# A change to a kernel

A Trainium2 kernel in raw Bass. Each change is traced through the code before it is run; then its result is given, and at the end why.

## The inputs

From the reference program:

~~~python
kernel_name = 'mk_decoder_postln_d1_seqx_r4_e58c83'
~~~

The reference program's inputs, by name, type and shape:

~~~text
x: float32 [4, 512, 512]
ctx_2048: float32 [4, 1601, 512]
mask_BxS2_bk0: bool [4, 1601]
L0_attn_Wq: float32 [512, 512]
L0_attn_Wk: float32 [512, 512]
L0_attn_Wv: float32 [512, 512]
L0_attn_Wo: float32 [512, 512]
L0_ffn_gate_w: float32 [16, 512]
L0_ffn_expert_bias: float32 [16]
L0_ffn_w_gate: float32 [16, 256, 512]
L0_ffn_w_up: float32 [16, 256, 512]
L0_ffn_w_down: float32 [16, 512, 256]
L0_ffn_sw_gate: float32 [256, 512]
L0_ffn_sw_up: float32 [256, 512]
L0_ffn_sw_down: float32 [512, 256]
~~~

## The kernel

This version passes the check below. Parts that the changes do not touch are left out, as marked.

~~~python
from contextlib import ExitStack
import numpy as np
import concourse.bass as bass
from concourse import mybir
F32 = mybir.dt.float32
F32R = mybir.dt.float32r
BF16 = mybir.dt.bfloat16
U8 = mybir.dt.uint8
U32 = mybir.dt.uint32
I32 = mybir.dt.int32
ALU = mybir.AluOpType
ACT = mybir.ActivationFunctionType
AX = mybir.AxisListType.X
P = 128
B, T, D = 4, 512, 512
NH, HD = 16, 32
M = 1601
E, I, TOPK = 16, 256, 4
EPS = 1e-5
MASKED = -1e30
TT = T // P
NT = B * TT
DC = D // P
IC = I // P
HG = NH * HD // P
GH = NH // HG
QK = 2 * GH * HD
GW = QK + GH * HD
# ... lines 29 to 33 left out
WE = 2 * DC * I + IC * D
# ... lines 35 to 37 left out
def self_attention(nc, sem, rows, xT, x, wqkvT, woT, rope, gather_x1):
    with ExitStack() as ctx:
        def sb(name, shape, dt=F32):
            return ctx.enter_context(nc.sbuf_tensor(name, shape, dt))
        x_raw = sb("x_raw", [P, DC, T])
        x_sp = sb("x_sp", [P, 2, DC, T], F32R)
        wqkv = sb("wqkv", [P, 2, DC, HG * GW], F32R)
        wo = sb("wo", [P, 2, HG, D], F32R)
        cos_t = sb("cos_t", [P, TT, GW - QK])
        sin_t = sb("sin_t", [P, TT, GW - QK])
# ... lines 48 to 53 left out
        p_t = sb("p_t", [P, GH, TT * (TT + 1) // 2 * P])
# ... lines 55 to 57 left out
        o_sp = sb("o_sp", [P, 2, HG, T], F32R)
# ... lines 59 to 61 left out
        mask_qk = sb("mask_qk", [P, P], BF16)
        mask_kq = sb("mask_kq", [P, P], BF16)
        ones = sb("ones", [P, HD])
        proj_ps = ctx.enter_context(nc.psum_tensor("proj_ps", [P, 4, 512], F32))
# ... lines 66 to 73 stand in the diff
        projected, roped = sem("projected"), sem("roped")
        v_copied = sem("v_copied")
        q_hi, q_lo, k_hi, k_lo = sem("q_hi"), sem("q_lo"), sem("k_hi"), sem("k_lo")
        turned, q_stacked, k_stacked = sem("turned"), sem("q_stacked"), sem("k_stacked")
        scored, maxed, max_hi, max_lo = sem("scored"), sem("maxed"), sem("max_hi"), sem("max_lo")
        max_turned = sem("max_turned")
        max_stacked_a, max_stacked_v = sem("max_stacked_a"), sem("max_stacked_v")
        scored_t, exped, summed = sem("scored_t"), sem("exped"), sem("summed")
        den_inv, o_scaled, o_hi, o_lo = sem("den_inv"), sem("o_scaled"), sem("o_hi"), sem("o_lo")
        out_proj, res_added = sem("out_proj"), sem("res_added")
# ... lines 84 to 133 stand in the diff
                nc.gpsimd.memset(ident_b[:, :], 1.0).then_inc(const_pool, 1)
                nc.gpsimd.memset(mask_qk[:, :], 0.0).then_inc(const_pool, 1)
                nc.gpsimd.memset(mask_kq[:, :], 0.0).then_inc(const_pool, 1)
                nc.gpsimd.memset(ones[:, :], 1.0).then_inc(const_pool, 1)
                pool.wait_ge(const_pool, 5)
                for m in (ident_f, ident_b):
                    nc.gpsimd.affine_select(out=m[:, :], in_=m[:, :], compare_op=ALU.is_equal, fill=0.0,
                                            base=0, pattern=[[-1, P]], channel_multiplier=1).then_inc(const_pool, 1)
                nc.gpsimd.affine_select(out=mask_qk[:, :], in_=mask_qk[:, :], compare_op=ALU.is_ge, fill=MASKED,
# ... lines 143 to 152 stand in the diff
                    nc.gpsimd.tensor_tensor(lo, src, hi.bitcast(F32), ALU.subtract).then_inc(q_lo, 1)
                def lo_out(g, hg):
                    pool.wait_ge(o_hi, g + 1)
                    nc.gpsimd.tensor_tensor(o_sp[:, 1, hg, :], o_f[:, :], o_sp[:, 0, hg, :].bitcast(F32),
# ... lines 157 to 180 stand in the diff
                    act.wait_ge(roped, g * 6 + 3)
                    act.wait_ge(turned, g * 2 * GH)
                    src, two_hi, _, _ = split_places(0)
                    nc.scalar.activation(two_hi, twice(src), ACT.Copy).then_inc(q_hi, 1)
                def hi_out(g, hg):
                    act.wait_ge(o_scaled, g + 1)
                    if hg == 0:
                        act.wait_ge(out_proj, g)
                    nc.scalar.activation(o_sp[:, 0, hg, :], o_f[:, :], ACT.Copy).then_inc(o_hi, 1)
                def group(b, hg, first, last):
                    g = b * HG + hg
                    act.wait_ge(scored_t, g * GH * TT)
                    for h in range(GH):
# ... lines 194 to 201 stand in the diff
                                             ACT.Copy).then_inc(max_stacked_a, 1)
                    act.wait_ge(summed, g)
                    for kc in range(TT):
                        w = T - kc * P
                        for h in range(GH):
                            n = kc * GH + h
                            act.wait_ge(scored_t, g * GH * TT + n + 1)
# ... lines 209 to 242 stand in the diff
                        nc.vector.tensor_tensor(qk_cos[:, s, :, :], proj_ps[:, :, part], cos_t[:, :, :],
                                                ALU.mult).then_inc(roped, 1)
                        swapped = proj_ps[:, :, part].rearrange("p t (n two) -> p t n two", two=2)[:, :, :, ::-1]
                        nc.vector.tensor_tensor(qk_sin[:, s, :, :].rearrange("p t (n two) -> p t n two", two=2),
                                                swapped, sin_t[:, :, :].rearrange("p t (n two) -> p t n two", two=2),
                                                ALU.mult).then_inc(roped, 1)
                        dve.wait_ge(roped, g * 6 + 3 * s + 2)
                        nc.vector.tensor_tensor(qk_cos[:, s, :, :], qk_cos[:, s, :, :], qk_sin[:, s, :, :],
                                                ALU.add).then_inc(roped, 1)
                    dve.wait_ge(roped, g * 6 + 6)
                    dve.wait_ge(turned, g * 2 * GH)
                    src, two_hi, hi, lo = split_places(1)
                    nc.vector.tensor_copy(two_hi, twice(src)).then_inc(k_hi, 1)
                    dve.wait_ge(k_hi, g + 1)
                    nc.vector.tensor_tensor(lo, src, hi.bitcast(F32), ALU.subtract).then_inc(k_lo, 1)
                sums_t = qk_sin[:, 0, :, :].rearrange("p t (n j) -> p (t n) j", j=HD)
                inv_t = qk_sin[:, 1, 0, 0:T // HD]
                def invert_sums(g, part):
                    if part == 0:
                        dve.wait_ge(summed, g + 1)
                        nc.vector.transpose(sums_t, den_ps[:, :].rearrange("p (n j) -> p n j", j=HD)
                                            ).then_inc(den_inv, 1)
                    elif part == 1:
                        dve.wait_ge(den_inv, g * 3 + 1)
                        nc.vector.reciprocal(inv_t, sums_t[:, :, 0]).then_inc(den_inv, 1)
                    elif part == 2:
                        dve.wait_ge(o_lo, g)
                        dve.wait_ge(den_inv, g * 3 + 2)
                        nc.vector.transpose(o_f[:, :].rearrange("p (n j) -> p n j", j=HD),
                                            inv_t.unsqueeze(2).broadcast_to([P, T // HD, HD])).then_inc(den_inv, 1)
                def finish_out(g):
# ... lines 274 to 279 stand in the diff
                        nc.vector.tensor_tensor(row, (o_ps, den_ps)[tt % 2][:, :], row, ALU.add
                                                ).then_inc(res_added, 1)
                        dve.wait_ge(res_added, b * TT + tt + 1)
                        gather_x1(b * TT + tt)
                def group(b, hg, first, last):
                    g = b * HG + hg
                    dve.wait_ge(scored_t, g * GH * TT)
                    for h in range(GH):
                        dve.wait_ge(turned, g * 2 * GH + 2 * h + 2)
                        nc.vector.tensor_copy(k_st[0:3 * HD, h, :], proj_ps[0:3 * HD, (2 * h + 1) % 4, :]
                                              ).then_inc(k_stacked, 1)
                    for qt in range(TT):
                        for h in range(GH):
# ... lines 293 to 298 left out
                            if n % 2 == 1 and n < 2 * GH and not first:
                                if n // 2 < 3:
                                    invert_sums(g - 1, n // 2)
                                elif n // 2 == 3:
                                    finish_out(g - 1)
# ... lines 304 to 308 left out
                    nc.vector.scalar_tensor_tensor(neg_max[:, :, :, 1], row_max[:, :, :], -1.0,
                                                   neg_max[:, :, :, 0].bitcast(F32), ALU.mult, ALU.subtract
                                                   ).then_inc(max_lo, 1)
                    if hg == 0 and not first:
                        add_residual(b - 1)
                    dve.wait_ge(max_turned, g + 1)
                    for h in range(1, GH, 2):
                        nc.vector.tensor_copy(q_st[3 * HD:P, h, :], den_ps[32 * h:32 * h + 32, :]
# ... lines 317 to 336 stand in the diff
                                              start=(c == 0 and n == 0), stop=(c == DC - 1 and n == 2))
                        if c == DC - 1 and n == 2:
# ... lines 339 to 344 stand in the diff
                        for c in range(HG):
                            for n, (os, ws) in enumerate(PASSES):
                                mm = nc.tensor.matmul((o_ps, den_ps)[tt % 2][:, :], o_sp[:, os, c, tt * P:(tt + 1) * P],
                                                      wo[:, ws, c, :], start=(c == 0 and n == 0),
                                                      stop=(c == HG - 1 and n == 2))
                        mm.then_inc(out_proj, 1)
                def scores(g, qt, half):
                    w = (qt + 1) * P
                    for h in range(2 * half, 2 * half + 2):
                        n = qt * GH + h
                        if qt == 0:
                            pe.wait_ge(q_stacked, g * GH + h + 1)
                            pe.wait_ge(k_stacked, g * GH + h + 1)
# ... lines 358 to 380 left out
                def values(g, hg, kc):
                    pe.wait_ge(exped, g * GH * TT + (kc + 1) * GH)
                    for h in range(GH):
                        nc.tensor.matmul(o_ps[h * HD:(h + 1) * HD, kc * P:T], v[:, hg % 2, kc, h * HD:(h + 1) * HD],
                                         p_t[:, h, p_at[kc]:p_at[kc] + T - kc * P],
                                         start=(kc == 0), stop=(kc == TT - 1))
                def weight_sums(g, kc):
                    for h in range(GH):
                        mm = nc.tensor.matmul(den_ps[h * HD:(h + 1) * HD, kc * P:T], ones[:, :],
                                              p_t[:, h, p_at[kc]:p_at[kc] + T - kc * P],
                                              start=(kc == 0), stop=(kc == TT - 1))
                    return mm
                def group(b, hg, first, last):
                    g = b * HG + hg
                    pe.wait_ge(q_lo, g + 1)
                    pe.wait_ge(roped, g * 6 + 5)
                    pe.wait_ge(v_copied, g + 1)
                    for n in range(2 * GH):
# ... lines 399 to 401 left out
                        if n >= 4:
                            pe.wait_ge(k_stacked if s else q_stacked, g * GH + h - 1)
                        for tt in range(TT):
                            mm = nc.tensor.transpose(proj_ps[0:3 * HD, n % 4, tt * P:(tt + 1) * P].bitcast(F32R),
# ... lines 406 to 424 stand in the diff
                    pe.wait_ge(o_scaled, g)
                    for qt in range(TT):
                        mm = nc.tensor.transpose(den_ps[:, qt * P:(qt + 1) * P].bitcast(F32R),
# ... lines 428 to 438 stand in the diff
                        values(g, hg, kc - 1)
                        scores_t(g, kc, 1)
                        weight_sums(g, kc - 1)
# ... lines 442 to 451 stand in the diff
    eps = ctx.enter_context(nc.sbuf_tensor(name + "_eps", [P, 1], F32))
    rstd = ctx.enter_context(nc.sbuf_tensor(name + "_rstd", [P, NT], F32))
    half_v = ctx.enter_context(nc.sbuf_tensor(name + "_half_v", [P, NT], F32))
    eps_set, gathered, aggregated = sem(name + "_eps_set"), sem(name + "_gathered"), sem(name + "_aggregated")
    rooted, inverted, normed = sem(name + "_rooted"), sem(name + "_inverted"), sem(name + "_normed")
    shifted = sem(name + "_shifted") if by_scalar else None
    def gather(t):
        nc.vector.bn_stats(stats[:, t, :], rows[:, t, :]).then_inc(gathered, 1)
# ... lines 460 to 465 left out
    def root(act, b):
        mine = slice(b * TT, b * TT + TT)
# ... lines 468 to 470 left out
    def normalise(dve, b):
        mine = slice(b * TT, b * TT + TT)
# ... lines 473 to 488 left out
        for t in range(b * TT, b * TT + TT):
            nc.vector.tensor_scalar(rows[:, t, :], rows[:, t, :], mean_var[:, t, 0:1], rstd[:, t:t + 1],
                                    ALU.subtract, ALU.mult).then_inc(normed, 1)
    def root_and_scale(act, b):
        root(act, b)
        act.wait_ge(shifted, b + 1)
        for t in range(b * TT, b * TT + TT):
            nc.scalar.activation(rows[:, t, :], rows[:, t, :], ACT.Identity, bias=half_v[:, t:t + 1],
                                 scale=rstd[:, t:t + 1]).then_inc(normed, 1)
    return gather, aggregate, root_and_scale if by_scalar else root, normalise, normed
def cross_attention(nc, sem, rows, x1_norm, ctxT, ctx_rows, mask, gather_x2):
    with ExitStack() as ctx:
        def sb(name, shape, dt=F32):
            return ctx.enter_context(nc.sbuf_tensor(name, shape, dt))
        _, aggregate, root, normalise, normed = x1_norm
# ... lines 504 to 506 left out
        cr = sb("cr", [P, 2, MC, D], F32R)
# ... lines 508 to 521 left out
        raw_in = [sem(f"c_raw_in{slot}") for slot in range(RING)]
# ... lines 523 to 530 left out
        SCALE = float(D) ** -0.5
        GR = M // D
        row_groups = [(c, min(c + GR, MC - 1)) for c in range(0, MC - 1, GR)] + [(MC - 1, MC)]
        LOADS = DC + len(row_groups)
        TG = [(c, min(c + 4, MC)) for c in range(0, MC, 4)]
        NG = len(TG)
        assert LOADS % RING == 0 and NG == 4 and LOADS == DC + 5 and TT == DC
        LATE_NORMS = {1: 2, TT + 1: 3}
        turns = [("x", t) for t in range(TT)]
        for t in range(NT):
            turns += [("w", t, i) for i in range(NG)]
# ... lines 542 to 544 left out
        def places(n):
# ... lines 546 to 549 left out
            return (raw[0:k, n % RING, 0:(c1 - c0) * D],
# ... lines 551 to 555 left out
        def turned_place(what):
            bank = turn_ps[:, place_in_turns[what] % 2, :]
            if what[0] == "x":
                cols = slice(what[1] % TT * P, (what[1] % TT + 1) * P)
# ... lines 560 to 564 left out
        with nc.Block() as block:
            @block.sync
            def _(sp):
                def load(b, n):
                    dst = places(n)[0]
                    if n < DC:
                        sp.dma_start(dst, ctxT[b, :, n, :]).then_inc(raw_in[n % RING], 16)
                    elif n < LOADS - 1:
                        c0, c1 = row_groups[n - DC]
                        sp.dma_start(dst.rearrange("p (c d) -> p c d", d=D),
# ... lines 575 to 585 left out
                for b in range(1, B):
# ... lines 587 to 593 left out
            def _(pool):
# ... lines 595 to 601 left out
                def set_bias(b):
# ... lines 603 to 605 left out
                    nc.gpsimd.tensor_scalar(mask_bias[:, b % 2, :], mask_u8[:, :], 1.0, -MASKED, ALU.subtract,
                                            ALU.mult).then_inc(bias_set, 1)
                set_bias(0)
                for b in range(1, B):
                    set_bias(b)
            @block.scalar
            def _(act):
                def hi_context(b, n):
# ... lines 614 to 618 left out
                    src, hi, _ = places(n)
                    nc.scalar.activation(hi, src, ACT.Copy).then_inc(raw_hi, 1)
                def hi_turned(what):
# ... lines 622 to 624 left out
                    elif what[1] >= TT:
                        act.wait_ge(scored, what[1] - TT + 1)
                    src, hi, _ = turned_place(what)
                    nc.scalar.activation(hi, src, ACT.Copy).then_inc(hi_done, 1)
                def exponentials(n):
                    qt = n % TT
                    act.wait_ge(maxed, n * 2 + 2)
                    if n >= 1:
                        act.wait_ge(turned, place_in_turns["w", n - 1, NG - 1] + 1)
# ... lines 634 to 636 left out
                def tile(n):
# ... lines 638 to 653 left out
                    if qt == TT - 2 and b + 1 < B:
# ... lines 655 to 657 left out
                    if qt == TT - 2 and b + 1 < B:
# ... lines 659 to 667 left out
                for b in range(1, B):
# ... lines 669 to 673 left out
            def _(dve):
                def lo_context(b, n):
                    src, hi, lo = places(n)
                    dve.wait_ge(raw_hi, b * LOADS + n + 1)
                    nc.vector.tensor_tensor(lo, src, hi.bitcast(F32), ALU.subtract).then_inc(raw_lo, 1)
                def lo_turned(what):
                    dve.wait_ge(hi_done, place_in_turns[what] + 1)
                    src, hi, lo = turned_place(what)
                    nc.vector.tensor_tensor(lo, src, hi.bitcast(F32), ALU.subtract).then_inc(lo_done, 1)
# ... lines 683 to 710 left out
                def write(n):
                    dve.wait_ge(inverted, n * 3 + 3)
                    dve.wait_ge(read_out, n + 1)
                    row = rows[:, n, :]
# ... lines 715 to 718 left out
                def tile(n):
# ... lines 720 to 740 left out
                    if qt == TT - 3 and b + 1 < B:
                        find_any(b + 1)
                    if qt == TT - 2 and b + 1 < B:
# ... lines 744 to 762 left out
                for b in range(1, B):
# ... lines 764 to 770 left out
            def _(pe):
                def turn(what):
# ... lines 773 to 775 left out
                    if what[0] == "x":
                        t = what[1]
                        pe.wait_ge(normed, t + 1)
                        for c in range(DC):
                            mm = nc.tensor.transpose(turn_ps[:, k % 2, c * P:(c + 1) * P],
                                                     rows[:, t, c * P:(c + 1) * P], ident[:, :])
# ... lines 782 to 815 left out
                def read(n, first, last):
# ... lines 817 to 819 left out
                    for c in range(first, last):
# ... lines 821 to 827 left out
                    if last == MC:
# ... lines 829 to 839 left out
                for i, (c0, c1) in enumerate(TG):
                    read(NT - 1, c0, c1)
                    if i + 2 < NG:
                        turn(("w", NT - 1, i + 2))
def route(nc, sem, rows, x2_norm, gate_wT, expert_bias, x2_rows, plan, load_shared, hi_shared):
    slot_of, weight_of, token_at, expert_at = plan
    _, x2_aggregate, x2_root, x2_normalise, x2_normed = x2_norm
    with ExitStack() as ctx:
        def sb(name, shape, dt=F32):
            return ctx.enter_context(nc.sbuf_tensor(name, shape, dt))
        MARKS = 4
        N_TILES = T * B // SLOTS
# ... lines 852 to 867 left out
        assert 2 ** 4 == E
        scan = sb("scan", [P, 2, E // 2 + E])
        place = sb("place", [P, NT, E])
# ... lines 871 to 881 left out
        earlier = sb("earlier", [P, P], BF16)
# ... lines 883 to 900 left out
        with nc.Block() as block:
            @block.sync
            def _(sp):
# ... lines 904 to 907 left out
                for b in range(B):
                    sp.wait_ge(x2_normed, b * TT + TT)
                    sp.dma_start(x2_rows[b * T:(b + 1) * T, :].rearrange("(t p) d -> p t d", p=P),
                                 rows[:, b * TT:(b + 1) * TT, :]).then_inc(x2_out, 16)
                sp.wait_ge(x2_out, B * 16)
            @block.gpsimd
            def _(pool):
# ... lines 915 to 928 left out
            def _(act):
                for b in range(B):
                    x2_root(act, b)
                act.wait_ge(gate_in, 32)
                nc.scalar.activation(gw_sp[:, 0, :, :], gw[:, :, :], ACT.Copy).then_inc(gw_hi, 1)
                def hi_x2(b):
                    if b >= 2:
                        act.wait_ge(logits, b - 1)
                    for c in range(DC):
                        act.wait_ge(turned, b * DC + c + 1)
                        nc.scalar.activation(x2_t[:, b % 2, 0, c, :], turn_ps[:, c, :], ACT.Copy).then_inc(x2_hi, 1)
                hi_x2(0)
                for b in range(B):
                    if b + 1 < B:
# ... lines 943 to 946 left out
                    nc.scalar.activation(logits_t[:, :], logit_ps[:, :], ACT.Copy).then_inc(logits_out, 1)
# ... lines 948 to 952 left out
                for t in range(NT):
# ... lines 954 to 956 left out
                    nc.scalar.activation(col_hot[:, t % MARKS, :, :], col_one[:, t % MARKS, :, :], ACT.Copy,
                                         scale=token_id[:, t:t + 1]).then_inc(col_set, 1)
                act.wait_ge(placed, NT)
                nc.scalar.activation(token_at[:, :], token_ps[:, 0:2 * TILES], ACT.Copy)
            @block.vector
            def _(dve):
# ... lines 963 to 966 left out
                def choose():
                    dve.wait_ge(scored, B)
# ... lines 969 to 990 left out
                    assert n_step[0] == N_COUNTED
# ... lines 992 to 1004 left out
                def lay_out():
# ... lines 1006 to 1027 left out
                    stepped(nc.vector.scalar_tensor_tensor(place[:, :, :],
# ... lines 1029 to 1033 left out
                    for j in range(TOPK):
                        stepped(nc.vector.tensor_tensor(picked[:, j, :, :], hit[:, j, :, :], place[:, :, :], ALU.mult))
# ... lines 1036 to 1055 left out
                for b in range(B):
# ... lines 1057 to 1059 left out
                nc.vector.tensor_tensor(gw_sp[:, 1, :, :], gw[:, :, :], gw_sp[:, 0, :, :].bitcast(F32),
                                        ALU.subtract).then_inc(gw_lo, 1)
                for b in range(B):
                    if b + 1 < B:
                        x2_normalise(dve, b + 1)
                    for c in range(DC):
                        dve.wait_ge(x2_hi, b * DC + c + 1)
                        nc.vector.tensor_tensor(x2_t[:, b % 2, 1, c, :], turn_ps[:, c, :],
                                                x2_t[:, b % 2, 0, c, :].bitcast(F32), ALU.subtract).then_inc(x2_lo, 1)
# ... lines 1069 to 1074 left out
            def _(pe):
                def turn(b, c):
# ... lines 1077 to 1080 left out
                    for t in range(TT):
                        mm = nc.tensor.transpose(turn_ps[:, c, t * P:(t + 1) * P],
                                                 rows[:, b * TT + t, c * P:(c + 1) * P], ident[:, :])
# ... lines 1084 to 1124 left out
                for b in range(B):
                    for c in range(DC):
                        logit(b, c)
                        if b + 1 < B:
# ... lines 1129 to 1133 left out
def routed_experts(nc, sem, w_experts, x2_rows, y_rows, plan, lo_shared):
    _, _, token_at, expert_at = plan
    with ExitStack() as ctx:
        def sb(name, shape, dt=F32):
            return ctx.enter_context(nc.sbuf_tensor(name, shape, dt))
        HALVES = SLOTS // P
        GATE, UP, DOWN = range(3)
        PART = WE // 3
        assert PART == DC * I == IC * D
        w_raw = sb("e_w_raw", [P, 2, 3, PART])
        w_sp = sb("e_w_sp", [P, 2, 3, 2, PART], F32R)
        index = sb("e_index", [P, 2, HALVES], U32)
        x_g = sb("e_x_g", [P, 2, HALVES, D])
# ... lines 1147 to 1150 left out
        y = sb("e_y", [P, 2, HALVES, D])
# ... lines 1152 to 1155 left out
        down_ps = ctx.enter_context(nc.psum_tensor("e_down_ps", [P, HALVES, D], F32))
        consts = sem("e_consts")
        w_in = [[sem(f"e_w_in{part}{par}") for par in range(2)] for part in range(3)]
        x_in = [[sem(f"e_x_in{half}{par}") for par in range(2)] for half in range(HALVES)]
        w_hi = [sem(f"e_w_hi{part}") for part in range(3)]
        w_lo = [sem(f"e_w_lo{part}") for part in range(3)]
        indexed, x_turned, x_hi, x_lo = sem("e_indexed"), sem("e_x_turned"), sem("e_x_hi"), sem("e_x_lo")
# ... lines 1163 to 1167 left out
        def steps(step, eng):
# ... lines 1169 to 1171 left out
            with eng.Fori(0, pairs) as pair:
# ... lines 1173 to 1176 left out
        def exists(m):
            return not isinstance(m, int) or 0 <= m < TILES
        def past(m, k):
            return not isinstance(m, int) or m >= k
        def times(m, par):
            return m - par + 2
        with nc.Block() as block:
            @block.sync
            def _(sp):
                def load(m, par, part, expert):
                    if past(m, 2):
                        sp.wait_ge(w_lo[part], m - 1)
                        sp.wait_ge(consts, 2)
                    sp.dma_start(w_raw[:, par, part, :],
                                 w_experts[bass.ds(expert, 1), :, part * PART:(part + 1) * PART]
                                 .rearrange("o p n -> p (o n)")).then_inc(w_in[part][par], 16)
                def which(m):
                    return sp.value_load(expert_at[0:1, bass.ds(m, 1)] if not isinstance(m, int)
# ... lines 1195 to 1214 left out
            def _(pool):
# ... lines 1216 to 1219 left out
                def step(n, par):
                    m, par = n + 3, 1 - par
                    if exists(m):
                        ready = m + 1 if isinstance(m, int) else pool.to_reg(m + 1)
                        pool.wait_ge(consts, 2)
                        pool.wait_ge(indexed, ready)
                        for half in range(HALVES):
# ... lines 1227 to 1229 left out
                            ).then_inc(x_in[half][par], 16)
                steps(step, pool)
            @block.scalar
            def _(act):
                def hi_w(m, par, part):
                    act.wait_ge(w_in[part][par], times(m, par) * 8)
                    if past(m, 2):
                        act.wait_ge(down_done if part == DOWN else up_done, m - 1 if part != DOWN else (m - 1) * HALVES)
                    nc.scalar.activation(w_sp[:, par, part, 0, :], w_raw[:, par, part, :], ACT.Copy
                                         ).then_inc(w_hi[part], 1)
                def step(n, par):
# ... lines 1241 to 1250 left out
                    if exists(n + 2):
                        m = n + 2
                        for i in range(2):
# ... lines 1254 to 1256 left out
                            nc.scalar.activation(x_t[:, par, 0, i * DC // 2:(i + 1) * DC // 2, :], turn_ps[:, i, :, :],
                                                 ACT.Copy).then_inc(x_hi, 1)
                    if exists(n + 1):
# ... lines 1260 to 1264 left out
                        nc.scalar.activation(h_sp[:, 1 - par, 0, :, :], h_f[:, 1 - par, :, :], ACT.Copy
                                             ).then_inc(h_hi, 1)
                    if exists(n):
# ... lines 1268 to 1270 left out
                        nc.scalar.activation(y[:, par, 0, :], down_ps[:, 0, :], ACT.Copy).then_inc(y_first, 1)
                steps(step, act)
            @block.vector
            def _(dve):
                def lo_w(m, par, part):
                    dve.wait_ge(w_hi[part], m + 1)
                    nc.vector.tensor_tensor(w_sp[:, par, part, 1, :], w_raw[:, par, part, :],
                                            w_sp[:, par, part, 0, :].bitcast(F32), ALU.subtract
                                            ).then_inc(w_lo[part], 1)
                def step(n, par):
                    if exists(n + 3):
                        m = n + 3
                        if past(m, 2):
                            for half in range(HALVES):
                                dve.wait_ge(x_in[half][1 - par], times(m, 1 - par) * 8 - 16)
# ... lines 1286 to 1290 left out
                    if exists(n + 2):
                        lo_w(n + 2, par, GATE)
                        lo_w(n + 2, par, UP)
                        for i in range(2):
                            dve.wait_ge(x_hi, (n + 2) * 2 + i + 1)
                            some = slice(i * DC // 2, (i + 1) * DC // 2)
                            nc.vector.tensor_tensor(x_t[:, par, 1, some, :], turn_ps[:, i, :, :],
                                                    x_t[:, par, 0, some, :].bitcast(F32), ALU.subtract
                                                    ).then_inc(x_lo, 1)
# ... lines 1300 to 1320 left out
            def _(pe):
                def front(m, par, part):
                    ps, free, done = ((gate_ps, silu_done, gate_done), (up_ps, h_done, up_done))[part]
                    pe.wait_ge(x_lo, m * 2 + 2)
                    pe.wait_ge(w_lo[part], m + 1)
                    if past(m, 2):
                        pe.wait_ge(free, m - 1)
                    for i in range(IC):
                        for c in range(DC):
                            at = c * I + i * P
# ... lines 1331 to 1335 left out
                def turn(m, par):
                    for half in range(HALVES):
                        pe.wait_ge(x_in[half][par], times(m, par) * 8)
                    for c in range(DC):
                        i = c // (DC // 2)
                        if c % (DC // 2) == 0 and past(m, 1):
                            pe.wait_ge(x_lo, (m - 1) * 2 + i + 1)
# ... lines 1343 to 1347 left out
                def back(m, par):
                    pe.wait_ge(h_lo, m + 1)
                    pe.wait_ge(w_lo[DOWN], m + 1)
# ... lines 1351 to 1371 left out
def combine(nc, sem, rows, w_sp, y_rows, plan, out):
    slot_of, weight_of, _, _ = plan
    with ExitStack() as ctx:
        def sb(name, shape, dt=F32):
            return ctx.enter_context(nc.sbuf_tensor(name, shape, dt))
        gather, aggregate, root, normalise, normed = layer_norm(nc, sem, ctx, rows, "norm3", by_scalar=True)
        RING = 4
        PART = WE // 3
# ... lines 1380 to 1395 left out
        y_in = [sem(f"y_in{slot}") for slot in range(RING)]
        added, stored = sem("y_added"), sem("f_stored")
        with nc.Block() as block:
            @block.sync
            def _(sp):
# ... lines 1401 to 1404 left out
                sp.wait_ge(stored, B * 16)
            @block.gpsimd
            def _(pool):
# ... lines 1408 to 1421 left out
            def _(act):
# ... lines 1423 to 1427 left out
                def front(b):
# ... lines 1429 to 1435 left out
                    nc.scalar.activation(h_sp[:, b % 2, 0, :, :], h_f[:, :, :], ACT.Copy).then_inc(h_hi, 1)
# ... lines 1437 to 1449 left out
            def _(dve):
# ... lines 1451 to 1455 left out
                def front(b):
# ... lines 1457 to 1462 left out
                    nc.vector.tensor_tensor(h_sp[:, b % 2, 1, :, :], h_f[:, :, :],
                                            h_sp[:, b % 2, 0, :, :].bitcast(F32), ALU.subtract).then_inc(h_lo, 1)
# ... lines 1465 to 1517 left out
            def _(pe):
# ... lines 1519 to 1526 left out
                def front(b):
                    pe.wait_ge(x2_lo, b * DC + DC)
                    for part, ps, start_at, free, done in ((0, gate_ps, 0, silu_done, gate_done),
# ... lines 1530 to 1535 left out
                        for i in range(IC):
                            for c in range(DC):
                                at = start_at + c * I + i * P
# ... lines 1539 to 1543 left out
                def back(b, next_x2=None):
                    pe.wait_ge(h_lo, b + 1)
                    for tt in range(TT):
# ... lines 1547 to 1549 left out
                        for i in range(IC):
                            at = 2 * PART + i * D
# ... lines 1552 to 1570 left out
def experts(nc, sem, rows, x2_norm, w_experts, gate_wT, expert_bias, out):
    with ExitStack() as ctx:
        slot_of = ctx.enter_context(nc.sbuf_tensor("slot_of", [P, TOPK, NT], U32))
        weight_of = ctx.enter_context(nc.sbuf_tensor("weight_of", [P, TOPK, NT], F32))
        token_at = ctx.enter_context(nc.sbuf_tensor("token_at", [P, 2 * TILES], F32))
        expert_at = ctx.enter_context(nc.sbuf_tensor("expert_at", [1, TILES], I32))
# ... lines 1577 to 1582 left out
        def hi_shared(act):
            act.wait_ge(shared_in, 16)
            nc.scalar.activation(shared_sp[:, 0, :], shared_raw[:, :], ACT.Copy).then_inc(shared_hi, 1)
        def lo_shared(dve):
            dve.wait_ge(shared_hi, 1)
            nc.vector.tensor_tensor(shared_sp[:, 1, :], shared_raw[:, :], shared_sp[:, 0, :].bitcast(F32),
                                    ALU.subtract).then_inc(shared_lo, 1)
        x2_rows = nc.dram_tensor("x2_rows", (NT * P, D), F32, kind="Internal").ap()
        y_rows = nc.dram_tensor("y_rows", (TILES * SLOTS, D), F32, kind="Internal").ap()
        route(nc, sem, rows, x2_norm, gate_wT, expert_bias, x2_rows, plan, load_shared, hi_shared)
        routed_experts(nc, sem, w_experts, x2_rows, y_rows, plan, lo_shared)
        combine(nc, sem, rows, shared_sp, y_rows, plan, out)
def decoder_block(nc, xT, x, ctxT, ctx_rows, mask, wqkvT, woT, rope, w_experts, gate_wT, expert_bias, out):
    with ExitStack() as ctx:
        def sem(name):
            return ctx.enter_context(nc.semaphore(name))
        rows = ctx.enter_context(nc.sbuf_tensor("rows", [P, NT, D], F32))
        x1_norm = layer_norm(nc, sem, ctx, rows, "norm1")
        self_attention(nc, sem, rows, xT, x, wqkvT, woT, rope, x1_norm[0])
        x2_norm = layer_norm(nc, sem, ctx, rows, "norm2")
        cross_attention(nc, sem, rows, x1_norm, ctxT, ctx_rows, mask, x2_norm[0])
        experts(nc, sem, rows, x2_norm, w_experts, gate_wT, expert_bias, out)
# ... lines 1605 to 1644 left out
~~~

## The check

Each version is built for the chip and then run in the instruction-level simulator with its race detector on. The run must end, and the outputs must be finite and agree with the reference within bounds. A version can fail by a data race, a semaphore race, a deadlock, NaN or inf, wrong values, a read of memory that it has not written, or a refusal by the build. The simulator fills memory that was never written with NaN and refuses most reads of bytes that still belong to an earlier tile. The race detector takes semaphore waits and drains, with what follows from them, as order. Queue order serves between TensorE's matmuls and transposes, except in the row-tile case below; on another engine it does not order a compute instruction's write after an earlier compute instruction's read, whatever the distance. It also counts as data races, when nothing orders them, two engines on one PSUM bank and 32-partition quadrant, reads included; two matmuls from different row tiles of one tiling mode into one bank and quadrant; and two Pool instructions in which different Q7 cores both read or both write the same 16 partitions, the cores being counted from each operand's start partition. A wait on an engine's compute instruction covers its earlier compute instructions. Most reads of SBUF or PSUM bytes last written under another tensor's name are refused, padding included.

## Change 1, to the kernel above

~~~diff
--- before.py
+++ after.py
@@ -66,8 +66,8 @@
         score_ps = ctx.enter_context(nc.psum_tensor("score_ps", [P, 2, 512], F32))
         o_ps = ctx.enter_context(nc.psum_tensor("o_ps", [P, 512], F32))
         den_ps = ctx.enter_context(nc.psum_tensor("den_ps", [P, 512], F32))
-        tables_in, x_in, rows_in = sem("tables_in"), sem("x_in"), sem("rows_in")
-        w_in = [sem(f"w_in{slot}") for slot in range(3)]
+        tables_in, x_in, rows_in, wo_in = sem("tables_in"), sem("x_in"), sem("rows_in"), sem("wo_in")
+        chunk_in = [sem(f"chunk_in{c}") for c in range(DC)]
         const_pool, const_ready = sem("const_pool"), sem("const_ready")
         w_hi, w_lo = sem("w_hi"), sem("w_lo")
         x_hi, x_lo = sem("x_hi"), sem("x_lo")
@@ -84,50 +84,42 @@
         NG = B * HG
         assert HG == TT
         p_at = [sum(TT - j for j in range(kc)) * P for kc in range(TT)]
-        W_LOADS = DC + 1
-        w_raw = p_t[:, :, :].rearrange("p h n -> p (h n)")
-        def weight_load(n):
-            slot = n % 3
-            if n < DC:
-                return slot, w_raw[:, slot * HG * GW:(slot + 1) * HG * GW], wqkv[:, 0, n, :], wqkv[:, 1, n, :]
-            assert (slot, n) == (1, DC) and HG * GW + HG * D <= 3 * HG * GW
-            return slot, w_raw[:, HG * GW:HG * GW + HG * D], *(wo[:, part, :, :].rearrange("p g n -> p (g n)")
-                                                               for part in range(2))
+        staged = rows[:, :, :].rearrange("p t d -> p (t d)")
+        assert DC * HG * GW + HG * D == NT * D
+        def w_places(c):
+            return staged[:, c * HG * GW:(c + 1) * HG * GW], wqkv[:, 0, c, :], wqkv[:, 1, c, :]
+        def wo_places():
+            return staged[:, DC * HG * GW:], *(wo[:, part, :, :].rearrange("p g n -> p (g n)") for part in range(2))
+        def x_places(b, i):
+            if b == 0:
+                return x_raw[:, i, :], x_sp[:, 0, i, :], x_sp[:, 1, i, :]
+            some = slice(i * P, (i + 1) * P)
+            return x_raw[:, :, some], x_sp[:, 0, :, some], x_sp[:, 1, :, some]
         def split_places(s):
             stack = qk_sp[:, s, :, :, :, :].rearrange("p t h n d -> p (t h) n d")
             src = qk_cos[:, s, :, :].rearrange("p t (h d) -> p (t h) d", d=HD)
             return src, (stack[:, :, 0:2, :], stack[:, :, 0:3:2, :])[s], stack[:, :, 0, :], stack[:, :, 2 - s, :]
         def twice(src):
             return src.unsqueeze(2).broadcast_to([P, TT * GH, 2, HD])
-        def groups(body, finish):
-            def run(eng):
+        def groups(body):
+            for b in range(B):
                 for hg in range(HG):
-                    body(0, hg, hg == 0, False)
-                with eng.Fori(1, B - 1) as b:
-                    for hg in range(HG):
-                        body(b, hg, False, False)
-                for hg in range(HG):
-                    body(B - 1, hg, False, hg == HG - 1)
-                finish()
-            return run
+                    body(b, hg, b == 0 and hg == 0, b == B - 1 and hg == HG - 1)
         with nc.Block() as block:
             @block.sync
             def _(sp):
-                sp.dma_start(x_raw[:, :, :], xT[0]).then_inc(x_in, 16)
-                for n in range(W_LOADS):
-                    if n == DC:
-                        sp.wait_ge(w_lo, 3)
-                    elif n >= 3:
-                        sp.wait_ge(w_lo, n - 2)
-                    slot, place, _, _ = weight_load(n)
-                    sp.dma_start(place, wqkvT[:, n, :] if n < DC else woT).then_inc(w_in[slot], 16)
-                    if n == 2:
-                        sp.dma_start(cos_t[:, :, :], rope[0]).then_inc(tables_in, 16)
-                        sp.dma_start(sin_t[:, :, :], rope[1]).then_inc(tables_in, 16)
-                sp.dma_start(rows[:, :, :], x).then_inc(rows_in, 16)
-                with sp.Fori(1, B) as b:
-                    sp.wait_ge(x_lo, b)
+                for c in range(DC):
+                    sp.dma_start(x_raw[:, c, :], xT[0, :, c, :]).then_inc(chunk_in[c], 16)
+                    sp.dma_start(w_places(c)[0], wqkvT[:, c, :]).then_inc(chunk_in[c], 16)
+                sp.dma_start(cos_t[:, :, :], rope[0]).then_inc(tables_in, 16)
+                sp.dma_start(sin_t[:, :, :], rope[1]).then_inc(tables_in, 16)
+                sp.dma_start(wo_places()[0], woT).then_inc(wo_in, 16)
+                for b in range(1, B):
+                    sp.wait_ge(x_lo, b * TT)
                     sp.dma_start(x_raw[:, :, :], xT[b]).then_inc(x_in, 16)
+                    if b == 1:
+                        sp.wait_ge(w_lo, DC + 1)
+                        sp.dma_start(rows[:, :, :], x).then_inc(rows_in, 16)
             @block.gpsimd
             def _(pool):
                 nc.gpsimd.memset(ident_f[:, :], 1.0).then_inc(const_pool, 1)
@@ -143,10 +135,10 @@
                                         base=0, pattern=[[-1, P]], channel_multiplier=1).then_inc(const_pool, 1)
                 nc.gpsimd.affine_select(out=mask_kq[:, :], in_=mask_kq[:, :], compare_op=ALU.is_ge, fill=MASKED,
                                         base=0, pattern=[[1, P]], channel_multiplier=-1).then_inc(const_pool, 1)
-                def lo_x(b):
-                    pool.wait_ge(x_hi, b + 1)
-                    nc.gpsimd.tensor_tensor(x_sp[:, 1, :, :], x_raw[:, :, :], x_sp[:, 0, :, :].bitcast(F32),
-                                            ALU.subtract).then_inc(x_lo, 1)
+                def lo_x(b, i):
+                    pool.wait_ge(x_hi, b * TT + i + 1)
+                    src, hi, lo = x_places(b, i)
+                    nc.gpsimd.tensor_tensor(lo, src, hi.bitcast(F32), ALU.subtract).then_inc(x_lo, 1)
                 def lo_q(g):
                     pool.wait_ge(q_hi, g + 1)
                     src, _, hi, lo = split_places(0)
@@ -157,24 +149,34 @@
                                             ALU.subtract).then_inc(o_lo, 1)
                 def group(b, hg, first, last):
                     g = b * HG + hg
+                    if hg == HG - 1 and not last:
+                        lo_x(b + 1, 2)
+                        lo_x(b + 1, 3)
                     if not first:
                         lo_out(g - 1, (hg - 1) % HG)
+                    if hg == HG - 2 and b < B - 1:
+                        lo_x(b + 1, 0)
+                        lo_x(b + 1, 1)
                     if not last:
                         lo_q(g + 1)
-                    if hg == HG - 2 and not (isinstance(b, int) and b == B - 1):
-                        lo_x(b + 1)
-                lo_x(0)
                 lo_q(0)
-                groups(group, lambda: lo_out(NG - 1, HG - 1))(pool)
+                groups(group)
+                lo_out(NG - 1, HG - 1)
             @block.scalar
             def _(act):
-                def split_x(b):
-                    act.wait_ge(x_in, b * 16 + 16)
-                    act.wait_ge(projected, b * (HG * TT))
-                    nc.scalar.activation(x_sp[:, 0, :, :], x_raw[:, :, :], ACT.Copy).then_inc(x_hi, 1)
+                def hi_x(b, i):
+                    if b >= 1:
+                        act.wait_ge(x_in, b * 16)
+                        act.wait_ge(projected, (b * HG - 1) * TT + i + 1)
+                    src, hi, _ = x_places(b, i)
+                    nc.scalar.activation(hi, src, ACT.Copy).then_inc(x_hi, 1)
+                def hi_wo():
+                    src, hi, _ = wo_places()
+                    act.wait_ge(wo_in, 16)
+                    nc.scalar.activation(hi, src, ACT.Copy).then_inc(w_hi, 1)
                 def keep_v(g, par):
                     act.wait_ge(projected, g * TT + TT)
-                    if not isinstance(g, int) or g >= 2:
+                    if g >= 2:
                         act.wait_ge(summed, g - 1)
                     nc.scalar.activation(v[:, par, :, :], proj_ps[:, :, QK:GW], ACT.Copy).then_inc(v_copied, 1)
                 def hi_q(g):
@@ -194,8 +196,14 @@
                         act.wait_ge(turned, g * 2 * GH + 2 * h + 1)
                         nc.scalar.activation(q_st[0:3 * HD, h, :], proj_ps[0:3 * HD, 2 * h % 4, :],
                                              ACT.Copy).then_inc(q_stacked, 1)
+                    if hg == HG - 1 and not last:
+                        hi_x(b + 1, 2)
+                        hi_x(b + 1, 3)
                     if not first:
                         hi_out(g - 1, (hg - 1) % HG)
+                    if hg == HG - 2 and b < B - 1:
+                        hi_x(b + 1, 0)
+                        hi_x(b + 1, 1)
                     act.wait_ge(max_turned, g + 1)
                     for h in range(0, GH, 2):
                         nc.scalar.activation(q_st[3 * HD:P, h, :], den_ps[32 * h:32 * h + 32, :],
@@ -209,34 +217,38 @@
                             nc.scalar.activation(p_t[:, h, p_at[kc]:p_at[kc] + w],
                                                  score_ps[:, n % 2, kc * P:T], ACT.Exp,
                                                  scale=float(HD) ** -0.5).then_inc(exped, 1)
-                            if n == 1 and not last:
+                            if n == GH + 1 and not last:
                                 keep_v(g + 1, (hg + 1) % 2)
                             if n == 2 * GH + 1 and not last:
                                 hi_q(g + 1)
-                    if hg == HG - 2 and not (isinstance(b, int) and b == B - 1):
-                        split_x(b + 1)
-                split_x(0)
-                for n in range(W_LOADS):
-                    slot, place, hi, _ = weight_load(n)
-                    act.wait_ge(w_in[slot], 16 * (n // 3 + 1))
-                    nc.scalar.activation(hi, place, ACT.Copy).then_inc(w_hi, 1)
+                    if g == 0:
+                        hi_wo()
+                for c in range(DC):
+                    act.wait_ge(chunk_in[c], 32)
+                    hi_x(0, c)
+                    src, hi, _ = w_places(c)
+                    nc.scalar.activation(hi, src, ACT.Copy).then_inc(w_hi, 1)
                 keep_v(0, 0)
                 hi_q(0)
-                act.wait_ge(w_lo, W_LOADS)
-                groups(group, lambda: hi_out(NG - 1, HG - 1))(act)
+                groups(group)
+                hi_out(NG - 1, HG - 1)
             @block.vector
             def _(dve):
                 dve.wait_ge(const_pool, 9)
                 nc.vector.tensor_copy(ident_r[:, :], ident_f[:, :]).then_inc(const_ready, 1)
                 nc.vector.memset(neg_max[:, :, :, :].bitcast(F32), 0.0).then_inc(const_ready, 1)
                 nc.vector.memset(k_st[3 * HD:P, :, :].bitcast(F32), 1.0).then_inc(const_ready, 1)
-                for n in range(W_LOADS):
+                def lo_w(n, places):
                     dve.wait_ge(w_hi, n + 1)
-                    _, place, hi, lo = weight_load(n)
-                    nc.vector.tensor_tensor(lo, place, hi.bitcast(F32), ALU.subtract).then_inc(w_lo, 1)
+                    src, hi, lo = places
+                    nc.vector.tensor_tensor(lo, src, hi.bitcast(F32), ALU.subtract).then_inc(w_lo, 1)
+                for c in range(DC):
+                    dve.wait_ge(x_hi, c + 1)
+                    src, hi, lo = x_places(0, c)
+                    nc.vector.tensor_tensor(lo, src, hi.bitcast(F32), ALU.subtract).then_inc(x_lo, 1)
+                    lo_w(c, w_places(c))
                 def rotate(g):
                     dve.wait_ge(projected, g * TT + TT)
-                    dve.wait_ge(v_copied, g + 1)
                     dve.wait_ge(q_lo, g)
                     for s in range(2):
                         part = slice(s * QK // 2, (s + 1) * QK // 2)
@@ -274,6 +286,7 @@
                     dve.wait_ge(den_inv, g * 3 + 3)
                     nc.vector.tensor_tensor(o_f[:, :], o_ps[:, :], o_f[:, :], ALU.mult).then_inc(o_scaled, 1)
                 def add_residual(b):
+                    dve.wait_ge(rows_in, 16)
                     for tt in range(TT):
                         dve.wait_ge(out_proj, b * TT + tt + 1)
                         row = rows[:, b * TT + tt, :]
@@ -317,20 +330,28 @@
                                               ).then_inc(max_stacked_v, 1)
                     if not last:
                         rotate(g + 1)
-                def finish():
-                    for part in range(3):
-                        invert_sums(NG - 1, part)
-                    finish_out(NG - 1)
-                    add_residual(B - 1)
+                    if g == 0:
+                        lo_w(DC, wo_places())
                 dve.wait_ge(tables_in, 32)
                 rotate(0)
-                dve.wait_ge(rows_in, 16)
-                groups(group, finish)(dve)
+                groups(group)
+                for part in range(3):
+                    invert_sums(NG - 1, part)
+                finish_out(NG - 1)
+                add_residual(B - 1)
             @block.tensor
             def _(pe):
                 products = [(tt, c, n) for tt in range(TT) for c in range(DC) for n in range(3)]
+                by_column = [(tt, c, n) for c in range(DC) for tt in range(TT) for n in range(3)]
                 def project(g, hg, start, stop):
-                    for tt, c, n in products[start:stop]:
+                    for tt, c, n in (products if g >= 1 else by_column)[start:stop]:
+                        if g == 0 and tt == 0 and n == 0:
+                            pe.wait_ge(x_lo, c + 1)
+                            pe.wait_ge(w_lo, c + 1)
+                        elif g >= 1 and c == 0 and n == 0:
+                            pe.wait_ge((q_stacked, k_stacked)[tt % 2], g * GH - 1 + tt // 2)
+                            if hg == 0:
+                                pe.wait_ge(x_lo, g // HG * TT + tt + 1)
                         xs, ws = PASSES[n]
                         mm = nc.tensor.matmul(proj_ps[:, tt, 0:GW], x_sp[:, xs, c, tt * P:(tt + 1) * P],
                                               wqkv[:, ws, c, hg * GW:(hg + 1) * GW],
@@ -339,6 +360,8 @@
                             mm.then_inc(projected, 1)
                 def project_out(b):
                     pe.wait_ge(o_lo, b * HG + HG)
+                    if b == 0:
+                        pe.wait_ge(w_lo, DC + 1)
                     for tt in range(TT):
                         if tt >= 2:
                             pe.wait_ge(res_added, b * TT + tt - 1)
@@ -406,19 +429,16 @@
                                                      qk_sp[:, s, tt, h, :, :].rearrange("p n d -> p (n d)"),
                                                      ident_r[:, :])
                         mm.then_inc(turned, 1)
-                    if hg == HG - 1 and not last:
-                        pe.wait_ge(x_lo, b + 2)
                     STEP = 5
                     for n in range(2 * TT):
                         scores(g, n // 2, n % 2)
-                        if n == 1 and not last:
-                            pe.wait_ge(q_stacked, g * GH + GH)
-                            pe.wait_ge(k_stacked, g * GH + GH)
-                        if n >= 1 and not last:
-                            project(g + 1, (hg + 1) % HG, (n - 1) * STEP, n * STEP)
+                        if not last:
+                            project(g + 1, (hg + 1) % HG, n * STEP, (n + 1) * STEP)
                     if hg == 0 and not first:
                         project_out(b - 1)
-                    at = (2 * TT - 1) * STEP
+                    at = 2 * TT * STEP
+                    if not last:
+                        project(g + 1, (hg + 1) % HG, at, at + 4)
                     pe.wait_ge(max_lo, g + 1)
                     if hg == 0 and not first:
                         pe.wait_ge(res_added, b * TT)
@@ -428,11 +448,9 @@
                                                  neg_max[:, qt, :, :].rearrange("p h n -> p (h n)"), ident_r[:, :])
                     mm.then_inc(max_turned, 1)
                     if not last:
-                        project(g + 1, (hg + 1) % HG, at, at + 7)
+                        project(g + 1, (hg + 1) % HG, at + 4, len(products))
                     pe.wait_ge(maxed, g * GH * TT + GH * TT)
                     scores_t(g, 0, 0)
-                    if not last:
-                        project(g + 1, (hg + 1) % HG, at + 7, len(products))
                     scores_t(g, 0, 1)
                     for kc in range(1, TT):
                         scores_t(g, kc, 0)
@@ -442,10 +460,9 @@
                     values(g, hg, TT - 1)
                     weight_sums(g, TT - 1).then_inc(summed, 1)
                 pe.wait_ge(const_ready, 3)
-                pe.wait_ge(w_lo, W_LOADS)
-                pe.wait_ge(x_lo, 1)
                 project(0, 0, 0, len(products))
-                groups(group, lambda: project_out(B - 1))(pe)
+                groups(group)
+                project_out(B - 1)
 def layer_norm(nc, sem, ctx, rows, name, by_scalar=False):
     stats = ctx.enter_context(nc.sbuf_tensor(name + "_stats", [P, NT, 6], F32))
     mean_var = ctx.enter_context(nc.sbuf_tensor(name + "_mean_var", [P, NT, 2], F32))
~~~

### Trace

1. Hunks in order.
   - Semaphores: `w_in` (3) becomes `chunk_in` (DC=4) plus `wo_in`.
   - Staging moves from `p_t` to `rows` (`staged`). `x_places` splits x by chunk for b=0 and by column tile for b≥1. `groups` becomes a full Python loop.
   - SP: loads per chunk on `chunk_in[c]`, then the tables, `wo`, later x on `x_in`, and `rows` behind `w_lo`.
   - Pool: `lo_x(b, i)` per tile, called in the third and fourth group of each batch.
   - ACT: `hi_x`, `hi_wo`; `keep_v` moves from n=1 to n=GH+1=5; the prologue is per chunk.
   - DVE: prologue with x and w low parts; `rotate` loses `dve.wait_ge(v_copied, g + 1)`; `add_residual` gains the `rows_in` wait; `lo_w(DC, ...)` comes at g=0.
   - PE: `by_column` for g=0; per-tile waits inside `project`; `project_out` waits on `w_lo`; the slices are redistributed.

2. Staging size. HG=4, GH=4, QK=256, GW=384. DC*HG*GW = 6144 and HG*D = 2048, which sum to 8192 = NT*D = 16*512. The assert holds and the last slice is exactly the `wo` part. The bytes are written and read under the name `rows`, so no foreign-name read arises.

3. First loads. Chunk c has two DMAs of 16 on `chunk_in[c]`, and ACT waits for 32, the full sum, so both have landed. `tables_in` gives 32 and `wo_in` gives 16; both are waited in full. The Trainium skill's DMA page warns against partial counts on a shared semaphore; none is used here.

4. Is `rows` overwritten by x while weights are still staged? SP does `sp.wait_ge(w_lo, DC + 1)`, so 5. The fifth `w_lo` comes from `lo_w(DC, ...)`, which waits for `w_hi` 5. All ACT and DVE reads of `staged` are therefore covered. The residual reads `rows` after `dve.wait_ge(rows_in, 16)`. This closes.

5. `x_raw` reuse. At b=1 SP waits for `x_lo` 4 from DVE, whose reads followed `x_hi` 4. At b=2 it waits for 8 and at b=3 for 12, both from Pool. Could DVE and Pool increments of `x_lo` mix? Pool's first is `lo_x(1,0)`, waiting for `x_hi` 5. ACT issues that after `projected` >= (4-1)*4+0+1 = 13, and PE passed `x_lo` 4 to get there. DVE's four are complete, so the increments are ordered.

6. Does `hi_x(b, i)` overwrite a tile still being read? It waits for `(b * HG - 1) * TT + i + 1`: for b=1, i=2 that is 15, which is group 3, tile 2. That group uses `products`, tile-major, and is the last reader of batch 0. The low part follows through `x_hi`. This closes, also for b=3: (12-1)*4+1 = 45 is group 11, tile 0.

7. PE slices: eight steps of 5 give 0..40, then 40..44, then 44..48. There are 4*4*3=48 products, so none is lost. For the next group's bank tt the last transpose is n=4+tt. Bank 0 is q head 2, count 4(g+1)-1; bank 1 is k head 2, the same count; banks 2 and 3 are head 3, count 4(g+1). The wait `g * GH - 1 + tt // 2` with the next g gives exactly these. In group 0, `by_column` opens four accumulation groups in four different banks, and each starts at c=0, so no `first_mm` clears another.

8. Cycle check on the x split. In group 2, ACT's `hi_x(1,0)` needs 12 products of group 3 and `hi_x(1,1)` needs 24. PE issues these in steps 0 to 4, before `max_turned`. PE's wait there is on stack copies that ACT and DVE already passed. In group 3, PE tile 2 needs `x_lo` 7. Pool runs `lo_x(1,2)` first in its group 3, and ACT runs `hi_x(1,2)` right after the q copies with `projected` 15 already met. No cycle is seen.

9. `wo`: ACT's `hi_wo` follows group 0's exponentials, DVE's `lo_w(DC)` follows `rotate(1)`, and PE needs `w_lo` 5 only in group 4. `hi_q(1)` needs `rotate(1)`, which stands before `lo_w`. This closes.

10. Now `rotate`. Its waits are `dve.wait_ge(projected, g * TT + TT)` and `dve.wait_ge(q_lo, g)`. It then reads `proj_ps[:, :, part]`, columns 0..255 of all four banks on all 128 partitions. ACT's `keep_v` waits for `projected` g*TT+TT and, for g>=2, `summed` g-1. It reads `proj_ps[:, :, QK:GW]`, columns 256..383 of the same four banks and partitions. Does anything still order the two?

11. At g=0 both wait for `projected` 4. DVE also needs `tables_in` 32 and `q_lo` 0, neither of which comes from `keep_v`. ACT waits for nothing DVE does in `rotate(0)`; its first `roped` wait is in `hi_q(0)`, after `keep_v(0)`. PE joins `v_copied` and `roped` only later, for the transposes. So `keep_v(0)` and the first `tensor_tensor` of `rotate(0)` start together on the same banks.

12. At later groups: `rotate(g+1)` waits for `q_lo` g+1, which follows `q_hi` g+1, ACT's `hi_q(g)` in the previous group, before `keep_v(g+1)`. On the ACT side `keep_v(g+1)` sits at n=5 of the exponentials and depends on scores and `projected`, not on `roped` of g+1. Moving it from n=1 to n=5 separates nothing by a wait. The pair stays unordered in every group. The removed `v_copied` wait was the only edge.

13. Does read against read matter? The Trainium skill's PSUM page says two engines on one bank and quadrant collide, ScalarE read with VectorE read included, even at disjoint columns. The check counts the same. Different columns of one bank therefore do not save it.

14. Weighing: staging, counts, x tiles, bank reuse and waits all close. The certain fault is the PSUM bank conflict between `keep_v(0)` and `rotate(0)`, met right after the first projection, before any output exists. Values would be right in a plain simulation, but the race detector should report a data race.

Verdict before the run: it fails with a data race (chance of passing: 4 in 100).

### Result

The version failed with a data race.

~~~text
PsumBankConflict: PSUM bank conflict (core 0): DVE READ(proj_ps) and the earlier Activation READ(proj_ps) both use PSUM bank 0, partitions 0-31, and nothing orders them: the earlier instruction is Activation instruction #9 and engine DVE is only synchronized with Activation instructions through #8.
Prior Instruction I-190 : ACT Activation wait:S[projected]>=4 out=[dt.float32@v_set:[[1024, 128], [1, 512]]] in=[dt.float32@proj_ps_set+256:[[2048, 128], [512, 4], [1, 128]], 0, 1, 0] func=ActivationFunctionType.Copy  update:S[v_copied]++1
Current Instruction I-1102 : DVE TensorTensor wait:S[q_lo]>=0 out=[dt.float32@qk_cos_set:[[1024, 128], [1, 512]]] in=[dt.float32@proj_ps_set:[[2048, 128], [512, 4], [1, 128]], dt.float32@cos_t_set:[[512, 128], [1, 512]]] op=AluOpType.mult  update:S[roped]++1
~~~

## Trying a fix

Steps 10 to 13 found it: ACT #9, `keep_v(0)` at columns 256 to 383, against the DVE `ALU.mult` of `rotate(0)`, waiting only for `q_lo` 0. Restoring `dve.wait_ge(v_copied, g + 1)` orders every group; the later `keep_v` position stays.

~~~diff
--- before.py
+++ after.py
@@ -250,4 +250,5 @@
                 def rotate(g):
                     dve.wait_ge(projected, g * TT + TT)
+                    dve.wait_ge(v_copied, g + 1)
                     dve.wait_ge(q_lo, g)
                     for s in range(2):
~~~

Both rotation products follow the ACT read of all four banks. The new risk is a cycle: `keep_v(g + 1)` at n=5 needs the next projections, `summed` g and scores of group g, none of which needs `rotate(g + 1)`, and `hi_q(g + 1)` comes later at n=9. In the prologue `keep_v(0)` precedes `hi_q(0)`. What remains is a second fault in the new x tiles or staging, for which the printed counts give no sign. Chance of passing: 89 in 100.

The patched version passed the check.

The pass confirms that the restored wait orders every `keep_v` and `rotate` pair in the simulator, with no cycle or second fault, while the other hunks stay; the patched version was not run on a chip. It cures the fault by taking back one line, and gives up the overlap of the two reads: `rotate(g + 1)` now follows the copy at n=5. The opposite order, `keep_v` waiting for the fifth `roped` of its group, is another place, untested.

## Why change 1 failed

The deciding rule is in the check's text and in the Trainium skill's PSUM page alike: two engines on one bank and quadrant need an order, even for two reads at disjoint columns. The removed wait supplied it in the passing kernel.

A chip is exposed too (not run): both readers can start once the first projection is done, and the PSUM page reports `PSUM_COLLISION` and mostly wrong data when a ScalarE read overlaps a VectorE read.

The trace in hindsight. Steps 10 to 13 decided it, and they hold: waits of both readers, same banks at g=0, then the read-against-read rule. Recounted: 6144 + 2048 = 8192; `projected` 13, 15 and 45; 8*5 + 4 + 4 = 48. Step 7's map from n to head rests partly on left-out lines, though the printed bank indices `2 * h % 4` and `(2 * h + 1) % 4` agree. Step 8's freedom from cycles also leans on left-out waits. The pass of the patched version, which keeps the staging, tile splits and slices, settles those doubts for the simulator. Step 12's unordered later groups were never reached, since the failing run stopped at group 0.

To carry over. When a wait between two accesses to PSUM is removed, check whether they are made by different engines on the same bank and 32-partition quadrant, and whether another wait still orders them. Two reads at disjoint columns count as well.
